# A change to a kernel

A Trainium2 kernel in raw Bass. Each change is traced through the code before it is run; then its result is given, and at the end why.

## The inputs

From the reference program:

~~~python
kernel_name = 'mk_cond_seq_d4_seqx_r8_1734e7'
~~~

The reference program's inputs, by name, type and shape:

~~~text
x: float32 [64, 32, 256]
itok_B_17_1546: int32 [64]
itok_B_1_2: int32 [64]
_lenS: int32 [64]
L0_cond_Wq: float32 [256, 256]
L0_cond_Wk: float32 [256, 256]
L0_cond_Wv: float32 [256, 256]
L0_cond_Wp: float32 [256, 256]
L0_cond_bp: float32 [256]
L0_cond_cW1: float32 [256, 1024]
L0_cond_cb1: float32 [1024]
L0_cond_cW2: float32 [1024, 256]
L0_cond_cb2: float32 [256]
L0_cond_mW1: float32 [512, 1024]
L0_cond_mb1: float32 [1024]
L0_cond_mW2: float32 [1024, 256]
L0_cond_mb2: float32 [256]
L1_cond_W_down: float32 [3, 256, 128]
L1_cond_b_down: float32 [3, 128]
L1_cond_W_up: float32 [3, 128, 256]
L1_cond_b_up: float32 [3, 256]
L1_cond_gamma: float32 [3, 256]
L1_cond_beta: float32 [3, 256]
L2_cond_W_down: float32 [3, 256, 128]
L2_cond_b_down: float32 [3, 128]
L2_cond_W_up: float32 [3, 128, 256]
L2_cond_b_up: float32 [3, 256]
L2_cond_ln_w: float32 [3, 256]
L2_cond_ln_b: float32 [3, 256]
L3_cond_W_down: float32 [3, 256, 128]
L3_cond_b_down: float32 [3, 128]
L3_cond_W_up: float32 [3, 128, 256]
L3_cond_b_up: float32 [3, 256]
L3_cond_ln_w: float32 [3, 256]
L3_cond_ln_b: float32 [3, 256]
~~~

## The kernel

This version passes the check below. Parts that the changes do not touch are left out, as marked.

~~~python
from contextlib import ExitStack
import concourse.bass as bass
from concourse import mybir
F32 = mybir.dt.float32
F32R = mybir.dt.float32r
I32 = mybir.dt.int32
ALU = mybir.AluOpType
ACT = mybir.ActivationFunctionType
AX = mybir.AxisListType
P = 128
B, T, V = 64, 32, 256
H = 4 * V
KD = 128
ROLES, LAYERS = 3, 3
VB = V // P
HB = H // P
Q = P // T
GT = 4
GR = GT * P
GB = GT * Q
NG = B // GB
# ... lines 22 to 24 left out
WIN = P // T
NW = B // WIN
MIXED = (4, 5)
MIXED_AT = MIXED[0] * WIN
MIXED_BATCHES = len(MIXED) * WIN
WAVES = {1: (0, 1, 2, 3), 2: (4, 5, 6, 7), 3: (8, 9, 10, 11), 4: (12, 13)}
LAST = (14, 15)
SLOTS = 4
SPOTS = 14
ROLE_COLS = NW - len(MIXED) + MIXED_BATCHES
# ... lines 35 to 40 left out
EARLY = 3
AW = 2 * V + 1
def build(nc, x, codes, roles, Wq, Wk, Wv, Wp, bp, cW1, cb1, cW2, cb2, mW1, mb1, mW2, mb2, adapters, out):
    x_rows = x.rearrange("b t v -> (b t) v")
    out_rows = out.rearrange("b t v -> (b t) v")
    with ExitStack() as ctx:
        def sb(name, shape, dt=F32, scope=ctx):
            return scope.enter_context(nc.sbuf_tensor(name, shape, dt))
        def sem(name):
            return ctx.enter_context(nc.semaphore(name))
        bank = [ctx.enter_context(nc.psum_tensor(f"bank{i}", [P, GR], F32)) for i in range(8)]
# ... lines 52 to 65 left out
        class Attention:
            def __init__(self, n, banks, scope):
                self.yz = sb(f"yz{n}", [P, VB, GR], scope=scope)
                self.xr = sb(f"xr{n}", [P, GT, V], scope=scope)
                self.pd = sb(f"pd{n}", [P, GT, P], scope=scope)
                self.row_max = sb(f"row_max{n}", [P, GT], scope=scope)
                self.shifted = sb(f"shifted{n}", [P, GT, T], scope=scope)
                self.expd = sb(f"expd{n}", [P, GT, T], scope=scope)
                self.row_sum = sb(f"row_sum{n}", [P, 2, GT], scope=scope)
                self.banks = [bank[b] for b in banks]
# ... lines 76 to 78 left out
        mixed_w = [sb(f"mixed_w{w}", [P, 2, AW]) for w in MIXED]
# ... lines 80 to 111 left out
        class Slot:
            def __init__(self, n):
                self.w = sb(f"adapter_w{n}", [P, 2, AW])
                self.rows = sb(f"adapter_rows{n}", [P, 2, V])
                self.up_bias = sb(f"up_bias{n}", [P, V])
# ... lines 117 to 123 left out
                self.rows_in = sem(f"adapter_rows_in{n}")
# ... lines 125 to 129 left out
                self.stored = sem(f"stored{n}")
        slots = [Slot(n) for n in range(SLOTS)]
# ... lines 132 to 144 left out
        class Last:
            def __init__(self, n, sum_bank, turn_bank):
                self.w = sb(f"last_w{n}", [P, LAYERS, AW])
                self.rows = sb(f"last_rows{n}", [P, LAYERS, 2, V])
                self.up_bias = sb(f"last_up_bias{n}", [P, V])
# ... lines 150 to 169 left out
                self.stored = sem(f"last_stored{n}")
        last = [Last(n, bank[n], bank[(4, 6)[n]]) for n in range(len(LAST))]
        first_y = [bank[0], bank[1]]
# ... lines 173 to 213 left out
        x_in = [sem(f"x_in{g}") for g in range(NG)]
        first_rows_in = [sem(f"first_rows_in{t}") for t in range(GT)]
        half_turned = sem("half_turned")
        half_xT_ready = sem("half_xT_ready")
        half_y_done = sem("half_y_done")
# ... lines 219 to 232 left out
        at_hi_ready = sem("at_hi_ready")
# ... lines 234 to 236 left out
        h_hi_ready = sem("h_hi_ready")
        h_lo_ready = sem("h_lo_ready")
        h_used = sem("h_used")
        cms_copied = sem("cms_copied")
        cms_hi_ready = sem("cms_hi_ready")
        cms_lo_ready = sem("cms_lo_ready")
# ... lines 243 to 250 stand in the diff
        def mm3(pe, o, w_hi_ap, w_lo_ap, r_hi_ap, r_lo_ap, first, last):
            pe.matmul(o, w_hi_ap, r_hi_ap, start=first, stop=False)
            pe.matmul(o, w_lo_ap, r_hi_ap, start=False, stop=False)
            return pe.matmul(o, w_hi_ap, r_lo_ap, start=False, stop=last)
        def linked(engine, counter, base):
# ... lines 256 to 261 left out
        def quarter(q):
            return slice(q * T, (q + 1) * T)
# ... lines 264 to 268 left out
        for n in range(HB - 2):
            core += [("D", n), ("H", n + 2)]
        core += [("D", HB - 2), ("Ha", HB), ("D", HB - 1), ("C", 0), ("Ha", HB + 1), ("Hb", HB), ("Hb", HB + 1)]
        for n in range(HB, 2 * HB - 2):
            core += [("D", n), ("H", n + 2)]
        core += [("D", 2 * HB - 2), ("D", 2 * HB - 1), ("F", 0)]
        ATTENTION = {0: {("H", 10): ("X", 2), ("H", 11): ("Y", 2), ("H", 13): ("S", 2), ("H", 14): ("P", 2),
                         ("H", 15): ("Z", 2)},
                     1: {("H", 2): ("A", 2), ("H", 3): ("B", 2), ("H", 4): ("X", 3), ("H", 5): ("Y", 3),
                         ("H", 6): ("S", 3), ("H", 7): ("P", 3), ("H", 11): ("Z", 3), ("H", 14): ("A", 3),
                         ("H", 15): ("B", 3)}}
        CHUNK_AT = {("H", n): n + 2 for n in range(2, 8)}
        SPOT = {step: n for n, step in enumerate(
            [("H", n) for n in range(2, HB)] + [("Ha", HB + 1)] + [("H", n) for n in range(HB + 2, 2 * HB)] +
            [("D", 2 * HB - 2)])}
        HALF = {step: n for n, step in enumerate(
            [("D", n) for n in range(1, HB - 1)] + [("Hb", HB + 1)] + [("D", n) for n in range(HB + 1, 2 * HB - 2)])}
        def turns(wave, spot):
            return [(w, spot - i) for i, w in enumerate(WAVES.get(wave, ()))]
        def ups(wave, spot):
            return [(w, at // 4) for w, at in turns(wave, spot) if at % 4 == 1 and 0 <= at // 4 < LAYERS]
        def downs(wave, spot):
            return [(w, at // 4) for w, at in turns(wave, spot) if at % 4 == 0 and 0 <= at // 4 < LAYERS]
        def norms(wave, spot):
            return [(w, at // 4) for w, at in turns(wave, spot) if at % 4 == 2 and 0 <= at // 4 < LAYERS]
        def starts(wave, spot):
# ... lines 295 to 304 stand in the diff
                for kind, w, layer in ([("U", *u) for u in ups(wave, spot)] + [("D", *d) for d in downs(wave, spot)] +
# ... lines 306 to 315 stand in the diff
        def slot_of(w):
            return slots[w % SLOTS]
        def w_loads(w, layer):
            return sum(1 for v in range(w % SLOTS, w + 1, SLOTS) if v not in MIXED for n in range(LAYERS)
                       if item(v, n) % 2 == item(w, layer) % 2 and (v < w or n <= layer))
        def row_loads(w, layer):
            return sum((WIN if v in MIXED else 1) * (2 if n == 0 else 1) for v in range(w % SLOTS, w + 1, SLOTS)
                       for n in range(LAYERS) if v < w or n <= layer)
        def batch_w(w, layer, q):
            return slot_of(w).w[:, q, :] if q < 2 else mixed_w[MIXED.index(w)][:, q - 2, :]
        def window_w(w, layer):
            return slot_of(w).w[:, item(w, layer) % 2, :]
        def w_is_in(engine, w, layer):
            if w in MIXED:
                engine.wait_ge(mixed_in[MIXED.index(w)], 16 * WIN * (layer + 1))
            else:
                engine.wait_ge(slot_of(w).w_in[item(w, layer) % 2], 16 * w_loads(w, layer))
        def x1_needed(w):
            return PRIMED + VB * next(n + 1 for n, (first, rows) in enumerate(GROUPS) if (w + 1) * P <= first + rows)
        def result_banks(g, n):
            first = 4 if GROUPS[g][0] >= AHEAD * GR and n < HB else 2
            return bank[first:first + VB]
        def columns(w):
            return slice(w * P, (w + 1) * P)
        def role_col(w):
            return w if w < MIXED[0] else w - len(MIXED) + MIXED_BATCHES
        def store_batches(engine, of_last, quarters):
            tail, n = last[of_last], ROLE_COLS + WIN * of_last
            places = [engine.value_load(role_table[0:1, n + q:n + q + 1], min_val=0, max_val=B - 1) for q in quarters]
            def go():
                engine.wait_ge(tail.x_ready, LAYERS + 1)
                for q, place in zip(quarters, places):
                    engine.dma_start(out[bass.ds(place, 1), :, :].rearrange("b t v -> (b t) v"), tail.x[quarter(q), :])\
                        .then_inc(tail.stored, 16)
# ... lines 350 to 352 left out
        def _(sp):
# ... lines 354 to 356 left out
            for at, n, b in ((CB1, 8, cb1), (MB1, 8, mb1), (BP, 2, bp), (CB2, 2, cb2), (MB2, 2, mb2)):
                sp.dma_start(bias_rows[at:at + n, :], b.rearrange("(j p) -> j p", p=P)).then_inc(bias_in, 16)
            n = 0
            for w, k in ((cW1, 1), (cW2, 4), (mW1, 1), (mW2, 4)):
                rows = w.rearrange("(c k p) m -> c p k m", k=k, p=P)
                for c in range(rows.shape[0]):
# ... lines 363 to 368 stand in the diff
                    sp.dma_start(stage[:, n % STAGES, :].rearrange("p (k m) -> p k m", k=k), rows[c])\
                        .then_inc(stage_in[n % STAGES], 16)
                    n += 1
            assert n == NCHUNK
            for layer, (wd, bd, wu, bu, gamma, beta) in enumerate(adapters):
                sp.dma_start(acol_rows[3 * layer:3 * layer + 3, :], bd).then_inc(adapter_in, 16)
# ... lines 375 to 419 left out
            def window_weights(w, layer):
                slot, k = slot_of(w), item(w, layer)
                if layer == 0:
                    roles_of[w] = ([role(MIXED[0] + WIN * MIXED.index(w) + q) for q in range(WIN)] if w in MIXED
                                   else [role(role_col(w))])
                if w in MIXED:
# ... lines 426 to 428 left out
                    else:
                        sp.wait_ge(filled[6], use["U", w, layer - 1] + 1)
                    for q in range(WIN):
                        load_w(batch_w(w, layer, q), roles_of[w][q], layer, mixed_in[MIXED.index(w)])
                else:
                    if k >= 2:
                        sp.wait_ge(slot.x_ready, k if w - SLOTS in MIXED and layer == 0 else k - 1)
                    load_w(slot.w[:, k % 2, :], roles_of[w][0], layer, slot.w_in[k % 2])
            def window_rows(w, layer):
                slot, k = slot_of(w), item(w, layer)
# ... lines 439 to 441 left out
                if w in MIXED:
                    for q in range(WIN):
                        load_rows(flat[quarter(q), :], roles_of[w][q], layer, T, slot.rows_in)
                        if layer == 0:
                            load_up_bias(slot.up_bias[quarter(q), :], roles_of[w][q], T, slot.rows_in)
                else:
                    load_rows(flat, roles_of[w][0], layer, P, slot.rows_in)
                    if layer == 0:
                        load_up_bias(slot.up_bias[:, :], roles_of[w][0], P, slot.rows_in)
            def last_weights():
                sp.wait_ge(h_used, PRIMED + 2 * HB * (NM - 1) + HB)
                for n, w in enumerate(LAST):
# ... lines 454 to 456 left out
                    load_up_bias(last[n].up_bias[:, :], roles_of[w][0], P, last[n].loaded)
# ... lines 458 to 475 left out
            for tail in last:
                sp.wait_ge(tail.stored, 16 * WIN)
        @block.gpsimd
        def _(pool):
# ... lines 480 to 500 left out
            def gather(g):
                for t in range(GT):
                    pool.indirect_dma_start(out=attention(g).xr[:, t, :], out_offset=None, in_=x_rows,
                                            in_offset=bass.IndirectOffsetOnAxis(ap=row_idx[:, g * GT + t:g * GT + t + 1],
                                                                                axis=0))\
                        .then_inc(x_in[g] if g else first_rows_in[t], 16)
            def store(x_tile, w, counter):
                pool.indirect_dma_start(out=out_rows, out_offset=bass.IndirectOffsetOnAxis(ap=row_idx[:, w:w + 1], axis=0),
                                        in_=x_tile[:, :], in_offset=None,
                                        bounds_check=B * T - 1, oob_is_err=False).then_inc(counter, 16)
# ... lines 511 to 513 left out
            pool.tensor_tensor(brow[:, 0, :], brow[:, 0, :], brow[:, 1, :], ALU.add).then_inc(brow_summed, 1)
# ... lines 515 to 517 left out
            def before(wave, spot):
                for w, layer in norms(wave, spot):
                    if layer == LAYERS - 1:
                        pool.wait_ge(slot_of(w).x_ready, item(w, layer) + 1)
                        store(slot_of(w).x, w, slot_of(w).stored)
            def after(wave, spot):
                for w, layer in ups(wave, spot):
                    slot, k = slot_of(w), item(w, layer)
# ... lines 526 to 541 left out
            for n, slot in enumerate(slots):
                pool.wait_ge(slot.stored, 16 * len(range(n, LAST[0], SLOTS)))
        @block.scalar
        def _(act):
# ... lines 546 to 548 left out
            def turned_weights(n):
                act.wait_ge(wT_turned, n + 1)
                act.activation(wT[:, n, :, :], two(bank[n][:, :]), ACT.Copy).then_inc(wT_copied, 1)
            def folded_weights(n):
                act.wait_ge(folded, n + 1)
                act.activation(fold[:, n, :, :], two(bank[3 - n][:, :]), ACT.Copy).then_inc(fold_ready, 1)
            def chunks(first, last_chunk):
                for c in range(first, last_chunk):
                    act.wait_ge(stage_in[c % STAGES], 16 * (c // STAGES + 1))
                    act.activation(high(slice(c * CHUNK, (c + 1) * CHUNK)), stage[:, c % STAGES, :], ACT.Copy)\
                        .then_inc(chunk_hi, 1)
            def first_half(stage_name, n):
                a, half_rows = attention(0), slice(n * GR // 2, (n + 1) * GR // 2)
                if stage_name == "X":
                    act.wait_ge(half_turned, n + 1)
                    act.activation(xT[:, :, half_rows], two(a.banks[n][:, :]), ACT.Copy).then_inc(half_xT_ready, 1)
                if stage_name == "Y":
                    act.wait_ge(half_y_done, n + 1)
                    act.activation(a.yz[:, :, half_rows], two(first_y[n][:, :]), ACT.Copy).then_inc(half_y_ready, 1)
            def attention_part(stage_name, g):
                a = attention(g)
                if stage_name == "X":
                    act.wait_ge(xT_turned, g)
                    for vb in range(VB):
                        act.activation(xT[:, vb, bass.ts(g, GR)], a.banks[vb][:, :], ACT.Copy).then_inc(xT_ready, 1)
                if stage_name == "Y":
                    act.wait_ge(y_done, g)
                    for vb in range(VB):
                        act.activation(a.yz[:, vb, :], a.banks[vb][:, :], ACT.Copy).then_inc(y_ready, 1)
                if stage_name == "S":
                    act.wait_ge(shifted_ready, g + 1)
                    act.activation(a.expd[:, :, :], a.shifted[:, :, :], ACT.Exp, scale=float(V) ** -0.5)\
                        .then_inc(exp_ready, 1)
                if stage_name == "Z":
                    act.wait_ge(z_done, g + 1)
                    for vb in range(VB):
                        act.activation(a.yz[:, vb, :], a.banks[vb][:, :], ACT.Copy).then_inc(z_ready, 1)
                if stage_name == "B":
                    for vb in range(VB):
                        act.wait_ge(at_done, VB * g + vb + 1)
                        act.activation(at_hi[:, g % 2, vb, :], a.banks[vb][:, :], ACT.Identity,
                                       bias=bias[:, BP + vb:BP + vb + 1]).then_inc(at_hi_ready, 1)
            def part(step, n, g):
                rows = slice(0, GROUPS[g][1])
                if step in ("H", "Hb"):
                    b = (CB1 if n < HB else MB1) + n % HB
                    act.wait_ge(hidden_done, 2 * HB * g + n + 1)
                    act.wait_ge(h_lo_ready, PRIMED + 2 * HB * g + max(n - 1, 0))
                    act.activation(h_full[:, n % 2, rows], bank[n % 2][:, rows], ACT.Gelu, bias=bias[:, b:b + 1])\
                        .then_inc(gelu_done, 1)
                    act.wait_ge(gelu_done, PRIMED + 2 * HB * g + n + 1)
                    act.wait_ge(h_used, PRIMED + 2 * HB * g + max(n - 1, 0))
                    act.activation(h_hi[:, n % 2, rows], h_full[:, n % 2, rows], ACT.Copy).then_inc(h_hi_ready, 1)
                if step == "C":
                    for vb in range(VB):
                        act.wait_ge(cms_copied, VB * g + vb + 1)
                        act.activation(cms_hi[:, vb, rows], cms[:, vb, rows], ACT.Copy).then_inc(cms_hi_ready, 1)
            def after(wave, spot):
                for w, layer in downs(wave, spot):
                    b = bank_of("D", w)
                    act.wait_ge(filled[b], use["D", w, layer] + 1)
# ... lines 610 to 616 stand in the diff
                    if n >= 2:
                        act.wait_ge(filled[6], use["U", *items[n - 2][1:]] + 1)
                    act.activation(window_h[:, n % 2, :], bank[b][:, 0:P], ACT.Gelu,
                                   bias=window_w(w, layer)[:, 2 * V:AW]).then_inc(emptied[b], 1)
# ... lines 621 to 627 stand in the diff
                        for q in range(WIN):
                            ins = act.activation(window_h[:, n % 2, quarter(q)], bank[b][:, quarter(q)], ACT.Gelu,
                                                 bias=batch_w(w, layer, q)[:, 2 * V:AW])
                        ins.then_inc(emptied[b], 1)
                for w, layer in turned(wave, spot):
                    n = order["T", w, layer]
                    act.wait_ge(filled[7], use["T", w, layer] + 1)
                    if n >= 2:
                        read_by = next(t[1:] for t, m in order.items() if t[0] == "T" and m == n - 2)
                        act.wait_ge(filled[bank_of("D", read_by[0])], use["D", *read_by] + 1)
                    act.activation(window_xT[:, n % 2, :, :], two(bank[7][:, 0:V]), ACT.Copy).then_inc(emptied[7], 1)
# ... lines 639 to 648 left out
            folded_weights(0)
            chunks(0, 1)
            folded_weights(1)
            act.wait_ge(bias_turned, 1)
            act.activation(bias[:, :], bank[3][:, 0:22], ACT.Copy).then_inc(bias_ready, 1)
            first_half("X", 0)
# ... lines 655 to 664 stand in the diff
            attention_part("S", 1)
            attention_part("B", 0)
            attention_part("Z", 1)
            for g in range(NM):
                for step in core:
                    part(*step, g)
                    if g == 0 and step == ("H", 1):
                        attention_part("B", 1)
# ... lines 673 to 676 left out
                    if g == 0 and step in CHUNK_AT:
                        chunks(CHUNK_AT[step], CHUNK_AT[step] + 1)
                    if g == 0 and step == ("H", 6):
                        act.wait_ge(acol_turned, 1)
                        act.activation(acol[:, :], bank[6][:, 0:21], ACT.Copy).then_inc(acol_ready, 1)
                    if step in ATTENTION.get(g, {}):
                        attention_part(*ATTENTION[g][step])
# ... lines 684 to 693 left out
        def _(dve):
# ... lines 695 to 710 left out
            link(dve.tensor_tensor(role_t, roles_i[:, :], neg, ALU.add))
# ... lines 712 to 716 left out
            dve.tensor_reduce(counts[:, :], same[:, :, :], AX.X, ALU.add)
# ... lines 718 to 724 left out
            link(dve.tensor_reduce(sums[:, :], parts[:, :, :], AX.X, ALU.add))
            dve.tensor_tensor(own_left, left_upto, left_before, ALU.subtract)
            link(dve.tensor_scalar(pure, all_before, nth, left_upto, ALU.add, ALU.subtract))
            dve.tensor_tensor(is_left, nth, own_left, ALU.is_lt)
            link(dve.tensor_scalar(place, pure, float(MIXED_AT), left_all, ALU.is_ge, ALU.mult))
            link(dve.tensor_tensor(pure, pure, place, ALU.add))
            link(dve.tensor_scalar(place, left_before, nth, float(MIXED_AT), ALU.add, ALU.add))
            link(dve.tensor_tensor(place, place, pure, ALU.subtract))
            link(dve.scalar_tensor_tensor(place, place, is_left, pure, ALU.mult, ALU.add))
# ... lines 734 to 740 left out
            dve.tensor_scalar(row_idx[:, :], bank[7][:, 0:NW], float(T), row_in_batch[:, :],
                              ALU.mult, ALU.add).then_inc(rows_known, 1)
            def sorted_roles():
                dve.wait_ge(sorted_ready, 1)
                dve.tensor_copy(role_table[:, :], bank[6][0:1, B:B + ROLE_COLS + LAST_BATCHES]).then_inc(roles_known, 1)
            def sorted_tables():
                dve.wait_ge(bias_ready, 1)
                for vb in range(VB):
                    ins = dve.tensor_scalar(cms_bias[:, vb, :], bank[6][:, 0:B], feature_id[:, vb:vb + 1],
                                            bias[:, CB2 + vb:CB2 + vb + 1], ALU.is_equal, ALU.add)
                ins.then_inc(tables_ready, 1)
            def down_biases():
# ... lines 753 to 755 left out
                dve.tensor_tensor(dbias[:, ROLES:ROLES * LAYERS], acol[:, ROLES:ROLES * LAYERS],
                                  bank[7][:, 0:ROLES * (LAYERS - 1)], ALU.subtract).then_inc(down_bias_ready, 1)
            def chunks(first, last_chunk):
                for c in range(first, last_chunk):
                    cols = slice(c * CHUNK, (c + 1) * CHUNK)
                    dve.wait_ge(chunk_hi, c + 1)
                    dve.tensor_tensor(low(cols), stage[:, c % STAGES, :], high(cols).bitcast(F32),
                                      ALU.subtract).then_inc(chunk_lo, 1)
            def attention_part(stage_name, g):
                a = attention(g)
                if stage_name == "S":
                    link = linked(dve, softmax_step, SOFTMAX_STEPS * g)
                    dve.wait_ge(scores_done, g + 1)
                    scores = a.banks[0][:, 0:GT * T].rearrange("p (i t) -> p i t", t=T)
                    link(dve.tensor_reduce(a.row_max[:, :], scores, AX.X, ALU.max))
                    dve.tensor_tensor(a.shifted[:, :, :], scores, a.row_max[:, :].unsqueeze(2).to_broadcast([P, GT, T]),
                                      ALU.subtract).then_inc(shifted_ready, 1)
                if stage_name == "P":
                    link = linked(dve, softmax_step, SOFTMAX_STEPS * g + 1)
                    dve.wait_ge(exp_ready, g + 1)
                    link(dve.tensor_reduce(a.row_sum[:, 0, :], a.expd[:, :, :], AX.X, ALU.add))
                    link(dve.reciprocal(a.row_sum[:, 1, :], a.row_sum[:, 0, :]))
                    link(dve.tensor_tensor(a.expd[:, :, :], a.expd[:, :, :],
                                           a.row_sum[:, 1, :].unsqueeze(2).to_broadcast([P, GT, T]), ALU.mult))
                    dve.wait_ge(pd_clear, 2)
                    for q in range(Q):
# ... lines 782 to 789 stand in the diff
            def part(step, n, g):
                first, size = GROUPS[g]
                rows, cols, batches = slice(0, size), slice(first, first + size), slice(first // T, (first + size) // T)
                if step in ("H", "Hb"):
                    dve.wait_ge(h_hi_ready, 2 * HB * g + n + 1)
                    dve.tensor_tensor(h_lo[:, n % 2, rows], h_full[:, n % 2, rows], h_hi[:, n % 2, rows].bitcast(F32),
                                      ALU.subtract).then_inc(h_lo_ready, 1)
                if step == "C":
                    if g == 0:
                        dve.wait_ge(chunk_lo, NCHUNK)
                    dve.wait_ge(h_used, PRIMED + 2 * HB * g + HB)
                    for vb in range(VB):
                        dve.tensor_tensor(
                            cms[:, vb, rows].rearrange("p (b t) -> p b t", t=T),
                            result_banks(g, 0)[vb][:, rows].rearrange("p (b t) -> p b t", t=T),
                            cms_bias[:, vb, batches].unsqueeze(2).to_broadcast([P, size // T, T]), ALU.add)\
                            .then_inc(cms_copied, 1)
# ... lines 807 to 810 left out
                if step == "H" and n - HB - 2 in range(VB):
                    vb = n - HB - 2
                    dve.tensor_tensor(xT[:, vb, cols], xT[:, vb, cols], cms[:, vb, rows], ALU.add).then_inc(base_ready, 1)
                if step == "F":
                    dve.wait_ge(h_used, PRIMED + 2 * HB * (g + 1))
                    dve.wait_ge(base_ready, VB * (g + 1))
                    for vb in range(VB):
                        dve.scalar_tensor_tensor(cms[:, vb, rows], result_banks(g, HB)[vb][:, rows], bias[:, MB2 + vb:MB2 + vb + 1],
                                                 xT[:, vb, cols], ALU.add, ALU.add).then_inc(mod_summed, 1)
                if step == "E":
                    for vb in range(VB):
                        dve.wait_ge(mod_summed, VB * g + vb + 1)
                        dve.tensor_scalar(xT[:, vb, cols], cms[:, vb, rows], 0.0, 1.0, ALU.max, ALU.min)\
                            .then_inc(x1_ready, 1)
            def before(wave, spot):
                for w, layer in norms(wave, spot):
                    slot, k = slot_of(w), item(w, layer)
                    dve.wait_ge(slot.rstd_ready, k + 1)
# ... lines 829 to 841 stand in the diff
                    if layer == 0:
                        dve.wait_ge(emptied[bank_of("S", w)], use["S", w, 0] + 1)
                    else:
                        dve.wait_ge(slot.x_ready, k)
                    dve.tensor_tensor(slot.y[:, :], bank[6][:, 0:V], slot.x[:, :], ALU.add).then_inc(emptied[6], 1)
            def after(wave, spot):
                for w, layer in ups(wave, spot):
                    slot, k = slot_of(w), item(w, layer)
                    dve.wait_ge(emptied[6], use["U", w, layer] + 1)
                    dve.bn_stats(slot.stats[:, :], slot.y[:, :]).then_inc(slot.stats_step, 1)
                    dve.wait_ge(slot.stats_step, 2 * k + 1)
                    dve.bn_aggr(slot.moments[:, :], slot.stats[:, :]).then_inc(slot.stats_step, 1)
                    dve.wait_ge(slot.stats_step, 2 * k + 2)
                    dve.tensor_scalar(slot.var[:, :], slot.moments[:, 1:2], EPS, None, ALU.add).then_inc(slot.var_ready, 1)
# ... lines 856 to 861 stand in the diff
                dve.tensor_tensor(tail.x[:, :], tail.sum_bank[:, 0:V], tail.up_bias[:, :], ALU.add).then_inc(tail.x_ready, 1)
            def last_stats(tail, layer):
                dve.wait_ge(tail.up_done, layer + 1)
                dve.bn_stats(tail.stats[:, :], tail.sum_bank[:, 0:V]).then_inc(tail.stats_step, 1)
            def last_centre(tail, layer):
                dve.wait_ge(tail.stats_step, 2 * layer + 1)
                dve.bn_aggr(tail.moments[:, :], tail.stats[:, :]).then_inc(tail.stats_step, 1)
                dve.wait_ge(tail.stats_step, 2 * layer + 2)
                dve.tensor_scalar(tail.var[:, :], tail.moments[:, 1:2], EPS, None, ALU.add).then_inc(tail.var_ready, 1)
                dve.scalar_tensor_tensor(tail.y[:, :], tail.sum_bank[:, 0:V], tail.moments[:, 0:1],
                                         tail.rows[:, layer, 0, :], ALU.subtract, ALU.mult).then_inc(tail.centred, 1)
            def last_norm(tail, layer):
                dve.wait_ge(tail.centred, layer + 1)
                dve.wait_ge(tail.rstd_ready, layer + 1)
# ... lines 876 to 885 stand in the diff
            attention_part("S", 1)
            attention_part("P", 1)
            attention_part("B", 0)
            for g in range(NM):
                for step in core:
                    if step in SPOT:
# ... lines 892 to 895 left out
                    if g == 0 and step == ("H", 1):
                        attention_part("B", 1)
                    if step in SPOT:
                        after(g, SPOT[step])
                    if g == 0 and step in CHUNK_AT:
                        chunks(CHUNK_AT[step], CHUNK_AT[step] + 1)
                    if g == 0 and step == ("H", 7):
                        down_biases()
                    if step in ATTENTION.get(g, {}):
                        attention_part(*ATTENTION[g][step])
# ... lines 906 to 917 left out
        def _(pe):
            pe.sem_inc(h_used, PRIMED)
            def turn_weights(n):
                pe.wait_ge(raw_in[n], 16)
                for eb in range(VB):
                    for db in range(VB):
                        ins = pe.transpose(bank[n][:, eb * V + db * P:eb * V + (db + 1) * P],
                                           raw[:, n, db, eb * P:(eb + 1) * P], ident[:, :])
                ins.then_inc(wT_turned, 1)
            def fold_weights(n, lhs, rhs):
                for db in range(VB):
                    for eb in range(VB):
                        ins = pe.matmul(bank[3 - n][:, db * V:(db + 1) * V], lhs[:, eb, db * P:(db + 1) * P],
# ... lines 931 to 936 left out
            for q in range(Q):
                ins = pe.matmul(bank[7][quarter(q), 0:NW], own_id[0:B, quarter(q)], onehot[:, q:B:Q],
# ... lines 939 to 941 left out
            pe.matmul(bank[6][:, 0:B], code_rep[:, :], onehot[:, :], start=True, stop=True)
            ends = MIXED_AT + MIXED_BATCHES
            for at, cols in ((0, slice(0, MIXED_AT, WIN)), (MIXED[0], slice(MIXED_AT, ends)),
                             (MIXED[0] + MIXED_BATCHES, slice(ends, B, WIN))):
                n = len(range(B)[cols])
                pe.matmul(bank[6][0:1, B + at:B + at + n], rk[:, 1, B:B + 1], onehot[:, cols], start=True, stop=True)
            pe.matmul(bank[6][0:1, B + ROLE_COLS:B + ROLE_COLS + LAST_BATCHES], own_id[0:B, 0:1], onehot[:, B - LAST_BATCHES:B],
# ... lines 949 to 951 left out
            def first_half(stage_name, n):
                a, half_rows = attention(0), slice(n * GR // 2, (n + 1) * GR // 2)
                if stage_name == "X":
                    for i in range(n * GT // 2, (n + 1) * GT // 2):
                        pe.wait_ge(first_rows_in[i], 16)
                        for vb in range(VB):
                            at = vb * GR // 2 + i % (GT // 2) * P
# ... lines 959 to 961 left out
                if stage_name == "Y":
# ... lines 963 to 967 left out
                    ins.then_inc(half_y_done, 1)
            def attention_part(stage_name, g):
                a, first = attention(g), g * GR
                if stage_name == "X":
                    pe.wait_ge(x_in[g], 16 * GT)
                    if g == 1:
                        pe.wait_ge(tables_ready, 1)
                    if g > 1:
                        pe.wait_ge(at_hi_ready, VB * (1 if g == 2 else 3))
                        pe.wait_ge(at_lo_ready, VB * (1 if g == 2 else 3))
                    for vb in range(VB):
                        for i in range(GT):
# ... lines 980 to 989 left out
                if stage_name == "S":
# ... lines 991 to 994 left out
                    for i in range(GT):
                        for k in range(VB):
                            for q in range(Q):
                                at = i * P + q * T
                                ins = pe.matmul(a.banks[0][quarter(q), i * T:(i + 1) * T], a.yz[:, k, at:at + T],
                                                xT[:, k, bass.ds(first + at, T)], start=(k == 0), stop=(k == VB - 1))
                    ins.then_inc(scores_done, 1)
                if stage_name == "Z":
                    pe.wait_ge(pd_ready, g + 1)
                    for vb in range(VB):
                        for i in range(GT):
# ... lines 1006 to 1015 left out
            def down_biases():
                pe.wait_ge(acol_ready, 1)
                for layer in range(1, LAYERS):
                    for r in range(ROLES):
                        at = ROLES * (layer - 1) + r
                        for k in range(VB):
                            c = 9 + VB * at + k
                            ins = pe.matmul(bank[7][:, at:at + 1], prep_w[:, at, k * KD:(k + 1) * KD],
                                            acol[:, c:c + 1], start=(k == 0), stop=(k == VB - 1))
                ins.then_inc(down_bias_done, 1)
            def part(step, n, g):
                first, size = GROUPS[g]
                rows, own, ring = slice(0, size), slice(first % GR, first % GR + size), first // GR % 2
                if step in ("H", "Ha", "Hb"):
                    w, j = (CW1, n) if n < HB else (MW1, n - HB)
                    k_all = VB if n < HB else 2 * VB
                    ks = range(VB) if step == "Ha" else range(VB, 2 * VB) if step == "Hb" else range(k_all)
                    if step != "Hb":
                        pe.wait_ge(gelu_done, PRIMED + 2 * HB * g + max(n - 1, 0))
                    if n == 0:
                        pe.wait_ge(at_hi_ready, VB * (first // GR + 1))
                        pe.wait_ge(at_lo_ready, VB * (first // GR + 1))
                    if g == 0 and n in (0, HB):
                        pe.wait_ge(chunk_lo, 2 if n == 0 else 8)
                    o = bank[n % 2][:, rows]
                    if n == HB and step == "Hb":
# ... lines 1042 to 1059 left out
                if step == "D":
                    w, j = (CW2, n) if n < HB else (MW2, n - HB)
                    pe.wait_ge(h_hi_ready, 2 * HB * g + n + 1)
                    results = result_banks(g, n)
                    if n in (0, HB):
                        if result_banks(g, 0)[0] is result_banks(g, HB)[0]:
                            if n == HB:
                                pe.wait_ge(cms_copied, VB * (g + 1))
                            elif g > 0:
# ... lines 1069 to 1077 stand in the diff
                        cols = slice(w + j * V + ob * P, w + j * V + (ob + 1) * P)
                        pe.matmul(results[ob][:, rows], high(cols), h_hi[:, n % 2, rows], start=(j == 0), stop=False)
                        pe.matmul(results[ob][:, rows], low(cols), h_hi[:, n % 2, rows], start=False, stop=False)
                    pe.wait_ge(h_lo_ready, PRIMED + 2 * HB * g + n + 1)
                    for ob in range(VB):
                        cols = slice(w + j * V + ob * P, w + j * V + (ob + 1) * P)
                        ins = pe.matmul(results[ob][:, rows], high(cols), h_lo[:, n % 2, rows], start=False,
                                        stop=(j == HB - 1))
# ... lines 1086 to 1093 stand in the diff
                        for q in range(WIN):
                            ins = pe.matmul(bank[6][quarter(q), 0:V], window_h[:, n % 2, quarter(q)],
                                            batch_w(w, layer, q)[:, V:2 * V], start=True, stop=True)
                    else:
                        ins = pe.matmul(bank[6][:, 0:V], window_h[:, n % 2, :], window_w(w, layer)[:, V:2 * V],
                                        start=True, stop=True)
                    ins.then_inc(filled[6], 1)
                for w, layer in downs(wave, spot):
                    b = bank_of("D", w)
# ... lines 1103 to 1105 left out
                    else:
                        pe.wait_ge(emptied[7], use["T", w, layer] + 1)
                    if use["D", w, layer]:
                        pe.wait_ge(emptied[b], use["D", w, layer])
                    for vb in range(VB):
                        rows = (xT[:, vb, columns(w)] if layer == 0
                                else window_xT[:, order["T", w, layer] % 2, vb, :])
                        down = slice(vb * KD, (vb + 1) * KD)
                        if w in MIXED:
                            for q in range(WIN):
                                ins = pe.matmul(bank[b][quarter(q), 0:KD], rows[:, quarter(q)], batch_w(w, layer, q)[:, down],
                                                start=(vb == 0), stop=(vb == VB - 1))
                        else:
                            ins = pe.matmul(bank[b][:, 0:P], window_w(w, layer)[:, down], rows,
                                            start=(vb == 0), stop=(vb == VB - 1))
                    ins.then_inc(filled[b], 1)
# ... lines 1122 to 1132 stand in the diff
                        ins = pe.transpose(bank[b][:, vb * P:(vb + 1) * P], xT[:, vb, columns(w)], ident[:, :])
                    ins.then_inc(filled[b], 1)
                for w, layer in turned(wave, spot):
                    slot, k = slot_of(w), item(w, layer - 1)
                    pe.wait_ge(slot.x_ready, k + 1)
                    if use["T", w, layer]:
                        pe.wait_ge(emptied[7], use["T", w, layer])
                    for vb in range(VB):
                        ins = pe.transpose(bank[7][:, vb * P:(vb + 1) * P], slot.x[:, vb * P:(vb + 1) * P], ident[:, :])
                    ins.then_inc(filled[7], 1)
# ... lines 1143 to 1173 left out
            pe.wait_ge(raw_in[3], 16)
            fold_weights(1, wT[:, 2], raw[:, 3])
            pe.wait_ge(bias_in, 16 * 5)
            pe.wait_ge(fold_ready, 1)
            pe.transpose(bank[3][:, 0:22], bias_rows[:, :], ident[0:22, 0:22]).then_inc(bias_turned, 1)
            first_half("X", 0)
# ... lines 1180 to 1187 stand in the diff
            pe.wait_ge(fold_ready, 2)
            attention_part("A", 0)
            attention_part("Z", 1)
            for g in range(NM):
                for step in core:
                    part(*step, g)
                    if g == 0 and step == ("H", 1):
                        attention_part("A", 1)
# ... lines 1196 to 1199 left out
                    if g == 0 and step == ("H", 6):
                        pe.wait_ge(at_hi_ready, VB * AHEAD)
                        pe.wait_ge(at_lo_ready, VB * AHEAD)
                        pe.wait_ge(adapter_in, 16 * ADAPTER_DMAS)
                        pe.transpose(bank[6][:, 0:21], acol_rows[:, :], ident[0:21, 0:21]).then_inc(acol_turned, 1)
                    if g == 0 and step == ("H", 7):
                        down_biases()
                    if step in ATTENTION.get(g, {}):
                        attention_part(*ATTENTION[g][step])
            pe.wait_ge(x1_ready, PRIMED + VB * NM)
            pe.wait_ge(gelu_done, PRIMED + 2 * HB * NM)
            pe.wait_ge(cms_copied, VB * NM)
            pe.wait_ge(emptied[6], used[6])
# ... lines 1213 to 1234 left out
def kernel(**inputs):
# ... lines 1236 to 1241 left out
    def declare(name):
        a = _np.ascontiguousarray(inputs[name])
        arrays[f"in_{name}"] = a
        return nc.dram_tensor(f"in_{name}", a.shape, _mybir.dt.from_np(a.dtype), kind="ExternalInput").ap()
    args = [declare(n) for n in _INS]
    adapters = [[declare(n) for n in names] for names in _INS_ADAPTERS]
    out = nc.dram_tensor("out_0", (64, 32, 256), _mybir.dt.float32, kind="ExternalOutput").ap()
# ... lines 1249 to 1251 left out
~~~

## The check

Each version is built for the chip and then run in the instruction-level simulator with its race detector on. The run must end, and the outputs must be finite and agree with the reference within bounds. A version can fail by a data race, a semaphore race, a deadlock, NaN or inf, wrong values, a read of memory that it has not written, or a refusal by the build. The simulator fills memory that was never written with NaN and refuses most reads of bytes that still belong to an earlier tile. The race detector takes semaphore waits and drains, with what follows from them, as order. Queue order serves between TensorE's matmuls and transposes, except in the row-tile case below; on another engine it does not order a compute instruction's write after an earlier compute instruction's read, whatever the distance. It also counts as data races, when nothing orders them, two engines on one PSUM bank and 32-partition quadrant, reads included; two matmuls from different row tiles of one tiling mode into one bank and quadrant; and two Pool instructions in which different Q7 cores both read or both write the same 16 partitions, the cores being counted from each operand's start partition. A wait on an engine's compute instruction covers its earlier compute instructions. Most reads of SBUF or PSUM bytes last written under another tensor's name are refused, padding included.

## Change 1, to the kernel above

~~~diff
--- before.py
+++ after.py
@@ -243,8 +243,8 @@
         base_ready = sem("base_ready")
         mod_summed = sem("mod_summed")
         x1_ready = sem("x1_ready")
-        filled = {b: sem(f"filled{b}") for b in (6, 7)}
-        emptied = {b: sem(f"emptied{b}") for b in (6, 7)}
+        filled = {b: sem(f"filled{b}") for b in (2, 3, 5, 6, 7)}
+        emptied = {b: sem(f"emptied{b}") for b in (2, 3, 5, 6, 7)}
         mixed_in = [sem(f"mixed_in{w}") for w in MIXED]
         stage_in = [sem(f"stage_in{s}") for s in range(STAGES)]
         block = ctx.enter_context(nc.Block())
@@ -295,10 +295,15 @@
             return [w for w, at in turns(wave, spot) if at == 0]
         def turned(wave, spot):
             return [(w, at // 4 + 1) for w, at in turns(wave, spot) if at % 4 == 3 and 1 <= at // 4 + 1 < LAYERS]
-        def bank_of(kind, w):
-            return {"U": 6, "T": 7, "S": 6, "D": 7, "M": 7}[kind]
+        def bank_of(kind, w, layer=0):
+            if kind == "S" and w >= SLOTS:
+                return 2
+            if kind == "M":
+                return 3 if w % SLOTS + 4 * layer < HB - 2 else 5
+            return {"U": 6, "T": 7, "S": 6, "D": 7}[kind]
         use, order = {}, {}
         used = {b: 0 for b in filled}
+        used_after = {}
         kinds = {k: 0 for k in "UDMST"}
         for wave in WAVES:
             for spot in range(SPOTS):
@@ -306,10 +311,11 @@
                                        [("M", *d) for d in downs(wave, spot) if d[0] in MIXED] +
                                        [("S", w, 0) for w in starts(wave, spot)] +
                                        [("T", *t) for t in turned(wave, spot)]):
-                    use[kind, w, layer] = used[bank_of(kind, w)]
+                    use[kind, w, layer] = used[bank_of(kind, w, layer)]
                     order[kind, w, layer] = kinds[kind]
-                    used[bank_of(kind, w)] += 1
+                    used[bank_of(kind, w, layer)] += 1
                     kinds[kind] += 1
+            used_after[wave] = dict(used)
         items = sorted((n, w, layer) for (kind, w, layer), n in order.items() if kind == "D")
         def item(w, layer):
             return LAYERS * (w // SLOTS) + layer
@@ -363,6 +369,7 @@
                     if n == EARLY:
                         for t in range(GT):
                             sp.wait_ge(first_rows_in[t], 16)
+                    if n == EARLY + 1:
                         sp.wait_ge(x_in[1], 16 * GT)
                     if n >= STAGES:
                         sp.wait_ge(chunk_lo, n - STAGES + 1)
@@ -610,7 +617,7 @@
                     if w in MIXED:
                         if order["M", w, layer]:
                             read_by = next(m[1:] for m, n in order.items() if m[0] == "M" and n == order["M", w, layer] - 1)
-                            act.wait_ge(filled[b], use["M", *read_by] + 1)
+                            act.wait_ge(filled[bank_of("M", *read_by)], use["M", *read_by] + 1)
                         act.activation(hidden_rows[:, :], bank[b][:, 0:KD], ACT.Copy).then_inc(emptied[b], 1)
                         continue
                     n = order["D", w, layer]
@@ -621,7 +628,7 @@
             def half(wave, spot):
                 for w, layer in downs(wave, spot):
                     if w in MIXED:
-                        b, n = bank_of("M", w), order["D", w, layer]
+                        b, n = bank_of("M", w, layer), order["D", w, layer]
                         act.wait_ge(filled[b], use["M", w, layer] + 1)
                         if n >= 2:
                             act.wait_ge(filled[6], use["U", *items[n - 2][1:]] + 1)
@@ -655,10 +662,10 @@
             first_half("X", 1)
             chunks(1, 2)
             first_half("Y", 0)
+            chunks(2, 3)
             first_half("Y", 1)
-            chunks(2, 3)
+            attention_part("X", 1)
             attention_part("S", 0)
-            attention_part("X", 1)
             chunks(3, 4)
             attention_part("Y", 1)
             attention_part("Z", 0)
@@ -782,8 +789,8 @@
                         ins = dve.transpose(a.pd[quarter(q), :, quarter(q)], a.expd[quarter(q), :, :])
                     ins.then_inc(pd_ready, 1)
                 if stage_name == "B":
-                    dve.wait_ge(at_hi_ready, VB * (g + 1))
-                    for vb in range(VB):
+                    for vb in range(VB):
+                        dve.wait_ge(at_hi_ready, VB * g + vb + 1)
                         dve.scalar_tensor_tensor(at_lo[:, g % 2, vb, :], a.banks[vb][:, :], bias[:, BP + vb:BP + vb + 1],
                                                  at_hi[:, g % 2, vb, :].bitcast(F32), ALU.add, ALU.subtract)\
                             .then_inc(at_lo_ready, 1)
@@ -829,13 +836,6 @@
                     dve.wait_ge(slot.centred, k + 1)
                     dve.scalar_tensor_tensor(slot.x[:, :], slot.y[:, :], slot.rstd[:, :], slot.rows[:, 1, :],
                                              ALU.mult, ALU.add).then_inc(slot.x_ready, 1)
-                for w in starts(wave, spot - 1):
-                    slot, b = slot_of(w), bank_of("S", w)
-                    dve.wait_ge(slot.rows_in, 16 * row_loads(w, 0))
-                    dve.wait_ge(filled[b], use["S", w, 0] + 1)
-                    if w >= SLOTS:
-                        dve.wait_ge(slot.stored, 16 * (w // SLOTS))
-                    dve.tensor_tensor(slot.x[:, :], bank[b][:, 0:V], slot.up_bias[:, :], ALU.add).then_inc(emptied[b], 1)
                 for w, layer in ups(wave, spot):
                     slot, k = slot_of(w), item(w, layer)
                     dve.wait_ge(filled[6], use["U", w, layer] + 1)
@@ -856,6 +856,13 @@
                     dve.wait_ge(slot.rows_in, 16 * row_loads(w, layer))
                     dve.scalar_tensor_tensor(slot.y[:, :], slot.y[:, :], slot.moments[:, 0:1], slot.rows[:, 0, :],
                                              ALU.subtract, ALU.mult).then_inc(slot.centred, 1)
+                for w in starts(wave, spot):
+                    slot, b = slot_of(w), bank_of("S", w)
+                    dve.wait_ge(slot.rows_in, 16 * row_loads(w, 0))
+                    dve.wait_ge(filled[b], use["S", w, 0] + 1)
+                    if w >= SLOTS:
+                        dve.wait_ge(slot.stored, 16 * (w // SLOTS))
+                    dve.tensor_tensor(slot.x[:, :], bank[b][:, 0:V], slot.up_bias[:, :], ALU.add).then_inc(emptied[b], 1)
             def last_sum(tail):
                 dve.wait_ge(tail.loaded, 16 * 3)
                 dve.wait_ge(tail.turned, 1)
@@ -876,10 +883,9 @@
                 dve.scalar_tensor_tensor(tail.x[:, :], tail.y[:, :], tail.rstd[:, :], tail.rows[:, layer, 1, :],
                                          ALU.mult, ALU.add).then_inc(tail.x_ready, 1)
             sorted_roles()
-            dve.wait_ge(first_rows_in[GT - 2], 16)
-            chunks(0, 2)
             sorted_tables()
-            chunks(2, 3)
+            dve.wait_ge(half_y_done, 1)
+            chunks(0, 3)
             attention_part("S", 0)
             attention_part("P", 0)
             chunks(3, 4)
@@ -1069,9 +1075,14 @@
                                 pe.wait_ge(mod_summed, VB * g)
                         elif n == HB:
                             pe.wait_ge(mod_summed, VB * g)
+                            for b in (2, 3):
+                                if used_after[g][b]:
+                                    pe.wait_ge(emptied[b], used_after[g][b])
                         else:
                             pe.wait_ge(at_lo_ready, VB * NG)
                             pe.wait_ge(cms_copied, VB * g)
+                            if used_after[g - 1][5]:
+                                pe.wait_ge(emptied[5], used_after[g - 1][5])
                     if g == 0 and n in (0, HB):
                         pe.wait_ge(chunk_lo, 4 if n == 0 else NCHUNK)
                     for ob in range(VB):
@@ -1086,8 +1097,11 @@
                     ins.then_inc(h_used, 1)
             def after(wave, spot):
                 for w, layer in ups(wave, spot):
-                    n, b = order["U", w, layer], bank_of("D", w)
-                    pe.wait_ge(emptied[b], use["M" if w in MIXED else "D", w, layer] + 1)
+                    n = order["U", w, layer]
+                    if w in MIXED:
+                        pe.wait_ge(emptied[bank_of("M", w, layer)], use["M", w, layer] + 1)
+                    else:
+                        pe.wait_ge(emptied[bank_of("D", w)], use["D", w, layer] + 1)
                     if use["U", w, layer]:
                         pe.wait_ge(emptied[6], use["U", w, layer])
                     if w in MIXED:
@@ -1122,11 +1136,19 @@
             def half(wave, spot):
                 for w, layer in downs(wave, spot):
                     if w in MIXED:
-                        b = bank_of("M", w)
-                        pe.wait_ge(emptied[b], use["M", w, layer])
+                        b = bank_of("M", w, layer)
+                        if b == 3:
+                            pe.wait_ge(mod_summed, VB * wave)
+                        else:
+                            pe.wait_ge(cms_copied, VB * (wave + 1))
+                        pe.wait_ge(emptied[bank_of("D", w)], use["D", w, layer] + 1)
+                        if use["M", w, layer]:
+                            pe.wait_ge(emptied[b], use["M", w, layer])
                         pe.transpose(bank[b][:, 0:P], hidden_rows[:, :], ident[:, :]).then_inc(filled[b], 1)
                 for w in starts(wave, spot):
                     b = bank_of("S", w)
+                    if b == 2:
+                        pe.wait_ge(mod_summed, VB * wave)
                     if use["S", w, 0]:
                         pe.wait_ge(emptied[b], use["S", w, 0])
                     for vb in range(VB):
@@ -1180,8 +1202,8 @@
             first_half("X", 1)
             first_half("Y", 0)
             first_half("Y", 1)
+            attention_part("X", 1)
             attention_part("S", 0)
-            attention_part("X", 1)
             attention_part("Y", 1)
             attention_part("Z", 0)
             attention_part("S", 1)
~~~

### Trace

1. The hunks in order:
   - `filled`/`emptied` gain semaphores for banks 2, 3, 5.
   - `bank_of` takes a layer: S of windows 4 and up goes to bank 2, M to bank 3 or 5. `use`/`used` follow, and `used_after` is new.
   - SP: the `x_in[1]` wait moves from chunk 3 to chunk 4.
   - ACT: the hidden_rows guard and the M read use the new bank.
   - ACT prologue: chunk 2 goes before `first_half("Y", 1)`, and X1 before S0.
   - DVE "B" waits per vb on `at_hi_ready`.
   - DVE start sums move from `before(spot + 1)` to the end of `after(spot)`.
   - DVE prologue: a `first_rows_in` wait goes, `sorted_tables` comes earlier, and `chunks(0, 3)` sits behind `half_y_done`.
   - PE D at n in (0, HB) gains waits on emptied 2, 3, 5.
   - PE U and M/S waits are rewritten.
   - PE prologue: X1 before S0.

2. Five names give ten semaphores where four stood, which is six more. The Trainium skill's overview gives 256 per NeuronCore, of which some are reserved. The full count is not printed, but four slots, two tails and the listed singles stay under that.

3. Which spots use which bank? `turns` gives `spot - i`, so a down of layer l is at spot i + 4l. Windows 4 and 5 have i = 0, 1: spots 0, 4, 8 and 1, 5, 9. `w % SLOTS + 4 * layer < HB - 2`, with HB = 8, puts spots 0, 1, 4, 5 in bank 3 and 8, 9 in bank 5. S is at spots 0 to 3, bank 2 from wave 2 on. Half 0 is at D1 and half 5 at D6; half 8 is at D10.

4. Who else holds banks 2, 3, 5 then? `result_banks` gives 4, 5 for n < HB when the group starts at AHEAD * GR or later, else 2, 3. The AHEAD line is left out. `pe.wait_ge(at_hi_ready, VB * AHEAD)` at H6 of g = 0, with B0 and B1 done by then and B2 only in g = 1, fits AHEAD = 2. So from g = 2 on, D0–D7 fill 4, 5 and D8–D15 fill 2, 3. Waves with w >= 4 begin at wave 2, so halves 0–5 find 2, 3 idle and halves 8, 9 find 5 idle after C.

5. Are earlier reads of those banks ordered? Bank 2/3: DVE "F" of group wave-1 reads them and increments `mod_summed` twice. PE waits `mod_summed, VB * wave`: for wave 2, 4, the total after g = 0 and 1. Bank 5: DVE "C" of group 2 brings `cms_copied` to 6, and PE waits `VB * (wave + 1)` = 6. Both close the collision hazard that the Trainium skill's PSUM page describes.

6. Are the next D matmuls ordered behind the new readers? D8 of g = 2 waits emptied[2] at `used_after[2][2]` = 4 (windows 4–7) and emptied[3] at 4 (M at spots 0, 1, 4, 5). All four M reads are ACT `half` gelus up to D6, before D8. D0 of g = 3 waits emptied[5] at `used_after[2][5]` = 2. `used_after` has keys 1 to 4; the branches run for g = 2 to 4 and g - 1 = 1 to 3, given the same-bank branch takes g = 0, 1. The assignment sits inside the wave loop after the spots. Closed.

7. M chain: D(4,0) in bank 7; ACT copies to `hidden_rows`, increments emptied[7]. PE now waits that explicitly, `use["D"] + 1`, since emptied[3] no longer implies it. Then it transposes into bank 3, filled[3] = 1. ACT gelu gives emptied[3] = 1; U waits that with `use["M"] + 1` = 1. For M(4,2), bank 5: use is 0, no empties wait, cms_copied covers it. Next hidden_rows write waits `filled[bank_of("M", *read_by)]`; read_by is (w, layer), so the bank is right even across the 3-to-5 change.

8. Bank 7 now carries D and T only. Does its numbering still match issue order? Per spot the list is U, D, M, S, T, and PE issues `after` (U, D), then `half` (M, S, T). ACT empties D then T in that order. Each of emptied[2], [6] comes from DVE alone and [3], [5], [7] from ACT alone, so no wait can be met by a different engine's increment.

9. Moved start sums: does DVE `after(s)` deadlock? At H(s+2) it waits for PE half(s), at D(s+1). That D needs h_hi and h_lo of n = s+1, which DVE produced at H(s+1). For s = 0: D1 needs h_lo of H1, done. M in the same half needs the ACT copy of D(4,0), an earlier spot step, and F of an earlier group. S5 needs emptied[2] = 1, from DVE `after(0)`. S1 of wave 1 in bank 6 needs emptied[6] after U(0,0), made in DVE `before(1)`. No cycle appears.

10. Could the row loads close a cycle? The sum waits `slot.rows_in`, and it now runs before norms(s+1). SP's ordering and lines 439–441 are left out; the printed body of `window_rows` shows layer 0 loading rows and up_bias, whose previous users belong to the preceding wave. Norms of that wave end at spot 13. Nothing printed makes it need a later norm.

11. Is slot.x safe to write earlier? For w = 4 `slot.stored` 16 covers window 0's store, which itself waited x_ready; filled[2] covers earlier PE reads of slot.x; the DVE read by U(0,2) is behind emptied[6], later waits and the norm. The first U then waits emptied[bank_of("S", w)], 2 or 6 correctly, before reading x.

12. "B": ACT vb reads bank vb, increments to VB*g + vb + 1, and only then DVE reads that bank while ACT may be in the other one. The at_lo overwrite for g = 2 follows at_done through at_hi_ready, and PE's earlier reads are covered by that. Closed.

13. Prologue: PE runs X0, X1, Y0, Y1 halves, then X1 group, S0. X1 group waits `x_in[1]` and `tables_ready`; DVE gives the latter right after `bias_ready`, ahead of its new `half_y_done` wait. ACT chunk 2 follows half Y0; its stage reuse, at worst, needs chunk_lo, which DVE issues after half_y_done 1, already reached. ACT X1 needs PE X1, which does not need S0; DVE S0 needs PE S0, fed by ACT Y1 half. ACT S0 comes after X1. Attention 1's banks are in left-out lines; the `tables_ready` wait suggests 6 and 7, whose DVE readers it covers. The removed `first_rows_in` wait guarded no data in chunks 0–2.

14. The riskiest new access is PE writing bank 2 for S and bank 3/5 for M inside another group's result banks; `mod_summed, VB * wave`, `cms_copied, VB * (wave + 1)` and the D8/D0 waits on `used_after` close it on both sides. The residue is in left-out SP order and bank assignments. The forecast is that the version passes.

Verdict before the run: it passes the check (chance of passing: 82 in 100).

### Result

The version passed the check. It also gave the right result on a Trainium2 chip.

## Why change 1 passed

A near version failed with a semaphore race:

~~~text
SemaphoreRace: DVE (I-2522) waits for semaphore $199 x_in1 >= 32, which can be met by Pool (I-1344) (incremented it to 16), Pool (I-1347) (incremented it to 32) and also by Pool (I-1350) (incremented it to 48), Pool (I-1353) (incremented it to 64): on hardware the wait may pass after either.
~~~

From that version to this one:

~~~diff
--- before.py
+++ after.py
@@ -885,5 +885,5 @@
             sorted_roles()
             sorted_tables()
-            dve.wait_ge(x_in[1], 16 * 2)
+            dve.wait_ge(half_y_done, 1)
             chunks(0, 3)
             attention_part("S", 0)
~~~

The near version shows the weak place: what DVE waits on before `chunks(0, 3)`. There it waited `dve.wait_ge(x_in[1], 16 * 2)`. `gather(1)` issues four indirect DMAs from Pool, each adding 16 to `x_in[1]`, for a full count of 64. The message names increments to 16 and 32, and also 48 and 64, as able to meet a wait of 32. That number therefore identifies no two particular gathers. The Trainium skill's DMA page gives the chip's side: engines finish independently, and a threshold below the total of DMAs in flight on one semaphore does not tell which bytes landed.

This version waits `dve.wait_ge(half_y_done, 1)`. The printed increment is one per half, `ins.then_inc(half_y_done, 1)`, on PE alone, and the skill has matmuls complete in program order. A value of 1 can only mean the first half. The other waits on `x_in[1]`, on SP and PE, ask for the full `16 * GT` = 64.

The new wait closes no printed cycle. ACT gives `bias_ready` before `first_half("X", 0)`, `sorted_tables()` precedes the wait, and the printed PE code up to `first_half("Y", 0)` shows no wait on `chunks(0, 3)`; that body is partly left out. Each chunk is still guarded by `chunk_hi`.

The trace in hindsight. One detail is false: step 9 has DVE producing h_hi as well as h_lo, but ACT's `part` makes h_hi and increments `h_hi_ready`; the conclusion of the step stands. Step 13 came nearest the deciding place: it tested `half_y_done` for deadlock and found that the removed `first_rows_in` wait guarded no data in those chunks. It did not ask whether the count 1 names one increment; step 8 asked that only of `emptied`. Steps 4 to 6 close the bank 2, 3 and 5 reuse and step 11 that of `slot.x`; the counts of step 6, 4, 4 and 2, recount correctly. Step 4 inferred AHEAD, step 10 rested on left-out row-load lines, and step 13 guessed attention 1's banks and left STAGES open. The pass settles that none of these gave a fault in the simulator.

To carry over. When a wait is moved to another semaphore to time some work, list every increment that can be pending on it: a threshold below the full total of several DMAs in flight together names none of them, while one engine's in-order count names a definite instruction.
